# A change to a kernel

A Trainium2 kernel in raw Bass. Each change is traced through the code before it is run; then its result is given, and at the end why.

## The inputs

From the reference program:

~~~python
kernel_name = 'mk_adj_ffn_d2_adj_r2_7bce83'
~~~

The reference program's inputs, by name, type and shape:

~~~text
x: float32 [128, 64, 256]
adj: float32 [128, 64, 64]
nodemask: float32 [128, 64]
L0_gnn_Wqk: float32 [256, 512]
L0_gnn_Wv: float32 [256, 256]
L0_ffn_wg: float32 [256, 8]
L0_ffn_bg: float32 [8]
L0_ffn_w1: float32 [8, 256, 512]
L0_ffn_w3: float32 [8, 256, 512]
L0_ffn_w2: float32 [8, 512, 256]
L1_gnn_W1: float32 [256, 256]
L1_gnn_b1: float32 [256]
L1_gnn_W2: float32 [256, 256]
L1_gnn_b2: float32 [256]
L1_gnn_W3: float32 [256, 256]
L1_gnn_b3: float32 [256]
L1_ffn_Wg: float32 [256, 16]
L1_ffn_bg: float32 [16]
L1_ffn_We: float32 [16, 256, 256]
L1_ffn_be: float32 [16, 256]
~~~

## The kernel

This version passes the check below. Parts that the changes do not touch are left out, as marked.

~~~python
from contextlib import ExitStack
import concourse.bass as bass
# ... lines 3 to 8 stand in the diff
ACT = mybir.ActivationFunctionType
AX = mybir.AxisListType
P = 128
GRAPHS, NODES, D = 128, 64, 256
TOKENS = GRAPHS * NODES
TILES = TOKENS // P
GT = 4
GROUPS = TILES // GT
KD = D // P
E0, F0 = 8, 512
KF = F0 // P
E1 = 16
FG = 6
PART_T0 = (0, FG * GT)
PART_T = (FG * GT, TILES - FG * GT)
HT = max(PART_T)
MOST_PAD = E0 * (P - 1) // P
# ... lines 26 to 31 stand in the diff
ATT_SCALE = 1.0 / float(D) ** 0.5
CONST = {}
_at = 0
# ... lines 35 to 41 stand in the diff
def wait(eng, sem, value):
    if isinstance(value, int) and value <= 0:
        return
    eng.wait_ge(sem, value)
class At:
    def __init__(self, h, parity, shift=0):
        self.n = 2 * h + parity + shift
        self.slot = (parity + shift) % 2
        self.used = h + (parity + shift) // 2
def straight(first, last, body):
    for k in range(first, last):
        body(k // 2, k % 2)
def looped(eng, first, last, body):
    with eng.Fori(first // 2, last // 2, 1) as h:
        body(h, 0)
        body(h, 1)
def program(nc, x, adjT, maskT, wqkT, wv, wg0, bg0, w1, w3, w2, gw, gb, wg1, bg1, we, be, const, out):
    ctx = ExitStack()
    with ctx:
        def sb(name, shape, dt=F32):
            return ctx.enter_context(nc.sbuf_tensor(name, shape, dt))
        def sem(name):
            return ctx.enter_context(nc.semaphore(name))
        def dram(name, rows):
            return nc.dram_tensor(name, [rows, D], F32, kind="Internal").ap()
        x1_dram = dram("x1_dram", TOKENS)
# ... lines 68 to 75 stand in the diff
        wv_sb = sb("wv_sb", [P, KD, D])
# ... lines 77 to 79 left out
        gb_sb = sb("gb_sb", [P, 3, D])
# ... lines 81 to 99 stand in the diff
        tt = c(GT * 2 * D, "p (j a k n) -> p j a k n", j=GT, a=2, k=KD)
        v_sb = c(2 * GT * D, "p (s j n) -> p s j n", s=2, j=GT)
# ... lines 102 to 143 stand in the diff
        rstd1 = sb("rstd1", [P, GT])
# ... lines 145 to 171 left out
        n_end = sb("n_end", [P, E0])
        n_base = sb("n_base", [P, E0])
        tile_e = sb("tile_e", [1, max(PART_ITEMS), E0])
        tile_ef = sb("tile_ef", [1, max(PART_ITEMS)])
# ... lines 176 to 183 stand in the diff
        lg_e = sb("lg_e", [2 * GT, E1])
        lg_k = sb("lg_k", [2 * GT, E1])
# ... lines 186 to 188 left out
        expert = sb("expert", [P, 2, GT], I32)
        bank = [ctx.enter_context(nc.psum_tensor(f"bank{i}", [P, 512], F32)) for i in range(8)]
# ... lines 191 to 195 left out
        wqk_in = sem("wqk_in")
# ... lines 197 to 203 stand in the diff
        x1_out = [sem(f"x1_out{s}") for s in range(2)]
# ... lines 205 to 242 left out
        routed = sem("routed")
        xg_in = [sem(f"xg_in{s}") for s in range(2)]
        slots_copied = sem("slots_copied")
# ... lines 246 to 268 stand in the diff
        mv3_done = sem("mv3_done")
# ... lines 270 to 277 left out
        x3_done = sem("x3_done")
# ... lines 279 to 290 left out
        spread_mm = sem("spread_mm")
# ... lines 292 to 298 stand in the diff
        act_held = sem("act_held")
        dve_held = sem("dve_held")
        pool_held = sem("pool_held")
        EARLY, CONSTS = 3, 10
        SCATTER_FROM = 12
# ... lines 304 to 310 stand in the diff
            return t[ds(g * (GT * P), GT * P), :].rearrange("(j p) n -> p j n", p=P)
        @blk.sync
        def _(sp):
            def load(dst, src, done):
                sp.dma_start(dst, src).then_inc(done, 16)
# ... lines 316 to 330 left out
            def load_x(g):
                wait(sp, x_copied, g.n - 1)
                sp.sem_inc(sp_held, 1)
                wait(sp, xn_done, GT * (g.n - 1))
                sp.dma_start(xin[:, g.slot], tokens4(x, g.n)).then_inc(xin_in[g.slot], 16)
            def store_x1(g):
                sp.wait_ge(x1_done, g.n + 1)
                sp.dma_start(tokens4(x1_dram, g.n), x1[:, g.slot]).then_inc(x1_out[g.slot], 16)
# ... lines 339 to 355 stand in the diff
                        load_x(At(h, par, 2))
                    if prev:
                        store_x1(g0)
                        store_n1(g0)
                return body
# ... lines 361 to 368 left out
            ):
                load(dst, src, consts_in)
            for part, end in enumerate(PART_ITEMS):
                sp.dma_start(xs_dram[part][(end - MOST_PAD) * P:end * P, :].rearrange("(i p) n -> p i n", p=P),
# ... lines 373 to 380 stand in the diff
                wait(sp, xsT_mm, i.n - 1)
                sp.dma_start(xs[:, i.slot], xs_dram[part][ds((i.n - part * FI) * P, P), :]
                             ).then_inc(xs_in[i.slot], 16)
            def store_rows(i, part):
                sp.wait_ge(y_ready, i.n + 1)
                sp.dma_start(ys_dram[part][ds((i.n - part * FI) * P, P), :], y_sb[:, i.slot]
                             ).then_inc(ys_out[i.slot], 16)
            def stage_f(load_part, store_part):
                def body(h, par):
                    load_rows(At(h, par), load_part)
                    store_rows(At(h, par, -4), store_part)
                return body
            def part_scattered(groups, part):
                for s in range(2):
                    sp.wait_ge(scattered[s], (groups // 2) * GT * 2 * 16)
                sp.wait_ge(padded, (part + 1) * E0 * 16)
            for s in range(2):
                sp.wait_ge(x1_out[s], 16 * GROUPS // 2)
# ... lines 399 to 406 stand in the diff
            straight(0, 4, lambda h, par: load_rows(At(h, par), 0))
            straight(4, 6, stage_f(0, 0))
            looped(sp, 6, FI - 1, stage_f(0, 0))
            straight(FI - 1, FI, stage_f(0, 0))
            part_scattered(GROUPS, 1)
            straight(FI, FI + 4, stage_f(1, 0))
            straight(FI + 4, FI + 5, stage_f(1, 1))
# ... lines 414 to 427 stand in the diff
                        load_c(At(h, par, 1))
                        load_adj_c(At(h, par, 1))
                    if prev:
                        store_out(At(h, par, -1))
                return body
            straight(1, 4, stage_c(True, True))
# ... lines 434 to 441 stand in the diff
        def _(pool):
# ... lines 443 to 445 left out
            def rsqrt(g, mv, mv_sem, ve, ve_sem, rstd, rstd_sem):
                pool.wait_ge(mv_sem, g.n + 1)
                pool.tensor_tensor(ve[:, :], mv[:, :, 1], const_of("eps"), ALU.add).then_inc(ve_sem, 1)
                pool.wait_ge(ve_sem, g.n + 1)
                pool.tensor_tensor(rstd[:, :], ve[:, :], const_of("minus_half"), ALU.pow).then_inc(rstd_sem, 1)
            def load_for_scatter(q):
                wait(pool, scattered[q.slot], 2 * GT * 16 * q.used)
                pool.wait_ge(n1_out[q.slot], 16 * (q.used + 1))
# ... lines 454 to 459 left out
            def scatter(q, turn, part):
                if turn == 0:
                    copy_slots(q)
                    pool.wait_ge(slots_copied, q.n + 1)
                    pool.wait_ge(xg_in[q.slot], 16 * (q.used + 1))
                    pool.sem_inc(pool_held, 1)
                for j in SCATTER_TILES[turn]:
                    for c in range(2):
# ... lines 468 to 473 stand in the diff
                    pool.indirect_dma_start(xs_dram[part], IndirectOffsetOnAxis(ap=at, axis=0),
                                            zero[:, :], None).then_inc(padded, 16)
            def stage_a(nxt, prev, scat):
                def body(h, par):
                    if scat:
                        q = At(h - SCATTER_FROM // 2, par)
                        load_for_scatter(At(h - SCATTER_FROM // 2, par, 1)) if scat == 1 else None
                        scatter(q, 0, 0)
                    if nxt:
                        rsqrt(At(h, par, 1), mv1, mv1_done, ve1, ve1_done, rstd1, rstd1_done)
                    if scat:
                        scatter(q, 1, 0)
                    if prev:
                        rsqrt(At(h, par, -1), mv2, mv2_done, ve2, ve2_done, rstd2, rstd2_done)
                    if scat:
                        scatter(q, 2, 0)
# ... lines 490 to 497 stand in the diff
            pad(0)
            straight(SCATTER_FROM, GROUPS - 1, stage_a(True, True, 1))
# ... lines 500 to 502 left out
            pool.wait_ge(routed, 2)
            load_for_scatter(At(FG // 2, 0))
            pad(1)
            def second(more):
# ... lines 507 to 518 stand in the diff
                pool.sem_inc(pool_held, 1)
                copy_slots(g)
                pool.wait_ge(slots_copied, GROUPS + g.n + 1)
                pool.sem_inc(pool_held, 1)
                for j in range(GT):
                    for c in range(2):
                        at = slot_now[:, g.slot, 2 * j + c:2 * j + c + 1].bitcast(U32)
                        pool.indirect_dma_start(yg[:, g.slot, j, c], None, ys_dram[part],
# ... lines 527 to 536 stand in the diff
                rsqrt(g, mv1, mv3_done, ve1, ve3_done, rstd1, rstd3_done)
            def stage_c(nxt2, nxt, cur, prev, part=0):
                def body(h, par):
                    if nxt2:
                        gather_y(At(h, par, 2), part)
                    if nxt:
                        norm2(At(h, par, 1))
                    if prev:
                        gather_be(At(h, par, -1))
                    if cur:
                        rsqrt(At(h, par), mv2, mv4_done, ve2, ve4_done, rstd2, rstd4_done)
                return body
            for s in range(2):
                pool.wait_ge(ys_out[s], 16 * ((FI + 1 - s) // 2))
            for s in range(2):
                pool.wait_ge(scattered[s], 2 * GT * 16 * GROUPS // 2)
# ... lines 553 to 560 stand in the diff
            for s in range(2):
                pool.wait_ge(ys_out[s], 16 * ITEMS // 2)
# ... lines 563 to 567 left out
        def _(act):
            act.wait_ge(early_in, 16 * EARLY)
            for b in range(2):
                act.wait_ge(mp_mm, b + 1)
                act.activation(mp[:, b], bank[b][:, 0:D], ACT.Copy).then_inc(mp_ready, 1)
# ... lines 573 to 609 left out
            def route_exps(part, k):
                act.wait_ge(route_exp, 6 * part + 2 * k + 1)
                act.activation(r_b[:, 0:PART_T[part], :], r_a[:, 0:PART_T[part], :], ACT.Exp
                               ).then_inc(route_exp, 1)
# ... lines 614 to 654 left out
# ... lines 655 to 660 stand in the diff
            def gelu(i):
# ... lines 662 to 683 stand in the diff
                               bank[pair][:, :], ACT.Copy).then_inc(a_ready[layer], 1)
# ... lines 685 to 688 left out
            def copy_n3T(g, pair):
# ... lines 690 to 692 left out
                for b in range(2):
                    ins = act.activation(
# ... lines 695 to 701 left out
            def stage_c(cur, prev):
                def body(h, par):
# ... lines 704 to 729 left out
        def _(pe):
# ... lines 731 to 785 left out
            def route_counts(part):
                pe.wait_ge(both_ready, part + 1)
                wait(pe, logit_ready, (ROUTE_STEPS[3] - 2, GROUPS)[part])
                n = PART_T[part] * E0
                a = both[:, 0:PART_T[part], :].rearrange("p t e -> p (t e)")
                pe.matmul(bank[7][:, 0:n], const_of("ones"), a, start=True, stop=True).then_inc(counts_mm, 1)
            def route_ranks(part):
                pe.wait_ge(counts_read, part + 1)
                n = PART_T[part] * E0
                a = both[:, 0:PART_T[part], :].rearrange("p t e -> p (t e)")
                pe.matmul(bank[7][:, 0:n], const_of("before"), a, start=True, stop=True).then_inc(ranks_mm, 1)
# ... lines 797 to 837 left out
# ... lines 838 to 862 stand in the diff
                for k in range(KF):
# ... lines 864 to 876 stand in the diff
                        h_transposes(At(h, par, -2))
                    if first:
                        rows_transposes(At(h, par))
                    if second:
                        up(At(h, par, -1))
                    if third:
                        down(At(h, par, -2))
# ... lines 884 to 898 stand in the diff
                for pair in range(2):
                    if layer == 0:
                        pe.wait_ge(n2_done, g.n + 1)
                        pe.wait_ge(adjc_in[g.slot], 32 * (g.used + 1))
                        src = n2[:, g.slot]
                        wait(pe, a_ready[2], 2 * (g.n - 1) + pair + 1)
                    else:
                        pe.wait_ge(relu_done[layer - 1], 2 * g.n + pair + 1)
                        src = hrelu
                        pe.wait_ge(a_ready[layer - 1], 2 * g.n + pair + 1)
                    for j in range(2):
                        for k in range(KD):
                            mm = pe.matmul(bank[pair][:, (j * KD + k) * P:(j * KD + k + 1) * P],
# ... lines 912 to 989 left out
        def _(dve):
# ... lines 991 to 1065 left out
            def step(ins):
                steps[0] += 1
                ins.then_inc(route_step, 1)
                dve.wait_ge(route_step, steps[0])
# ... lines 1070 to 1072 left out
            class Route:
                def __init__(self, part):
                    self.part, self.T, self.t0 = part, PART_T[part], PART_T0[part]
                    self.a, self.b, self.c, self.p, self.both = (
                        v[:, 0:self.T, :] for v in (r_a, r_b, r_c, r_p, both))
                    self.pick = [pick[:, c, 0:self.T, :] for c in range(2)]
                    self.k = r_k[:, 0:self.T]
# ... lines 1080 to 1149 left out
                def places(self):
                    n, items = self.T * E0, PART_ITEMS[self.part]
# ... lines 1152 to 1154 left out
                    dve.sem_inc(rank_read, 1)
# ... lines 1156 to 1161 left out
                    step(dve.tensor_tensor(tile_e[:, 0:items, :],
                                           const_of("tile_start", 1)[:, 0:items].unsqueeze(2)
# ... lines 1164 to 1171 stand in the diff
            def stage_a(nxt, cur, prev, route=None):
                def body(h, par):
# ... lines 1174 to 1212 left out
            straight(GROUPS, GROUPS + 1, stage_a(False, False, True))
# ... lines 1214 to 1230 stand in the diff
                ins.then_inc(x2_done, 1)
            def stats_x2(g):
                dve.wait_ge(x2_done, g.n + 1)
                norm_stats(g, x2[:, g.slot], st1, st3_done, mv1, mv3_done, n2_done)
            def norm_x2(g):
                dve.wait_ge(rstd3_done, g.n + 1)
                wait(dve, a_mm[0], 2 * (g.n - 1))
# ... lines 1238 to 1248 stand in the diff
                wait(dve, hsT_mm, i.n - 1)
# ... lines 1250 to 1262 stand in the diff
                        copy_y(At(h, par, -2))
# ... lines 1264 to 1275 stand in the diff
            norm_x2(At(0, 0))
            looped(dve, X2_AT, ITEMS, stage_f(True, True, True))
            straight(ITEMS, ITEMS + 1, stage_f(False, True, True))
            straight(ITEMS + 1, ITEMS + 2, stage_f(False, False, True))
            def add_bias(g, layer):
                for pair in range(2):
# ... lines 1282 to 1285 left out
                    else:
                        wait(dve, x3_done, g.n)
# ... lines 1288 to 1299 left out
            def apply_x3(g):
                dve.wait_ge(rstd4_done, g.n + 1)
                wait(dve, n3T_mm, 2 * g.n)
                for j in range(GT):
                    ins = norm_rows(g, j, n3, x3[:, g.slot], mv2, rstd2)
# ... lines 1305 to 1313 left out
            def graph_gate(g):
# ... lines 1315 to 1333 left out
                dve.sem_inc(spread_done, 1)
            def take_gate(g):
                dve.wait_ge(spread_mm, g.n + 1)
                wait(dve, out_done, g.n - 1)
                wait(dve, beg_in[g.slot], GT * 16 * g.used)
                dve.tensor_copy(gate[:, g.slot], bank[4][:, E1:E1 + GT])
# ... lines 1340 to 1361 stand in the diff
                    if cur:
# ... lines 1363 to 1382 left out
                        apply_x3(g)
# ... lines 1384 to 1392 stand in the diff
            straight(GROUPS - 2, GROUPS - 1, stage_c(True, True, True))
            straight(GROUPS - 1, GROUPS, stage_c(False, True, True))
            straight(GROUPS, GROUPS + 1, stage_c(False, False, True))
def shape_constants():
# ... lines 1397 to 1399 left out
    def put(name, value):
        n, at = CONST[name]
        c[:, at:at + n] = value
# ... lines 1403 to 1406 left out
    put("own_tile", (i[:, None] // 2) == np.arange(GT)[None, :])
    put("rev0", E0 - np.arange(E0))
# ... lines 1409 to 1414 stand in the diff
    put("eps", EPS)
    put("minus_half", -0.5)
# ... lines 1417 to 1428 left out
        return nc.dram_tensor(name, a.shape, mybir.dt.from_np(a.dtype), kind="ExternalInput").ap()
# ... lines 1430 to 1438 left out
        w1=give("in_w1", L0_ffn_w1), w3=give("in_w3", L0_ffn_w3), w2=give("in_w2", L0_ffn_w2),
# ... lines 1440 to 1442 left out
        we=give("in_we", L1_ffn_We), be=give("in_be", L1_ffn_be),
# ... lines 1444 to 1449 left out
~~~

## The check

Each version is built for the chip and then run in the instruction-level simulator with its race detector on. The run must end, and the outputs must be finite and agree with the reference within bounds. A version can fail by a data race, a semaphore race, a deadlock, NaN or inf, wrong values, a read of memory that it has not written, or a refusal by the build. The simulator fills memory that was never written with NaN and refuses most reads of bytes that still belong to an earlier tile.

## Change 1, to the kernel above

~~~diff
--- before.py
+++ after.py
@@ -3,6 +3,7 @@
 from concourse import mybir
 from concourse.bass import IndirectOffsetOnAxis, ds
 F32 = mybir.dt.float32
+F32R = mybir.dt.float32r
 I32 = mybir.dt.int32
 U32 = mybir.dt.uint32
 ALU = mybir.AluOpType
@@ -26,6 +27,8 @@
 PART_ITEMS = tuple(2 * t + MOST_PAD for t in PART_T)
 FI = PART_ITEMS[0]
 ITEMS = sum(PART_ITEMS)
+WEIGHTS = 2 * KD * F0 + KF * D
+LOADS = 2 * E0
 SPARE = E0
 EPS = 1e-5
 JITTER2 = 2.0 * 0.01
@@ -35,7 +38,7 @@
 for _name, _n in (("ident", P), ("before", P), ("ones", P), ("half_of", P), ("own_tile", GT),
                   ("rev0", E0), ("rev1", E1), ("restart0", E0 * PART_T[0]),
                   ("restart1", E0 * PART_T[1]), ("tile_start", max(PART_ITEMS)), ("row", 1),
-                  ("spare0", SPARE), ("spare1", SPARE), ("eps", GT), ("minus_half", GT)):
+                  ("spare0", SPARE), ("spare1", SPARE), ("last0", E0), ("last1", E0), ("eps", GT), ("minus_half", GT)):
     CONST[_name] = (_n, _at)
     _at += _n
 CONST_COLS = _at
@@ -68,8 +71,13 @@
         n1_dram = dram("n1_dram", TOKENS)
         xs_dram = [dram(f"xs_dram{part}", (PART_ITEMS[part] + SPARE) * P) for part in range(2)]
         ys_dram = [dram(f"ys_dram{part}", PART_ITEMS[part] * P) for part in range(2)]
-        big = sb("big", [P, E0 * (2 * KD * F0 + KF * D)])
-        mid = sb("mid", [P, 14336])
+        work = sb("work", [P, 25600])
+        w_hi = sb("w_hi", [P, 2 * WEIGHTS], F32R)
+        w_lo = sb("w_lo", [P, 2 * WEIGHTS], F32R)
+        xsT_hi = sb("xsT_hi", [P, 2, KD * P], F32R)
+        xsT_lo = sb("xsT_lo", [P, 2, KD * P], F32R)
+        hsT_hi = sb("hsT_hi", [P, 2, F0], F32R)
+        hsT_lo = sb("hsT_lo", [P, 2, F0], F32R)
         cst = sb("cst", [P, CONST_COLS])
         mask = sb("mask", [P, TILES])
         mp = sb("mp", [P, KD, D])
@@ -81,19 +89,18 @@
         wg1_sb = sb("wg1_sb", [P, KD, E1])
         bg1_sb = sb("bg1_sb", [2 * GT, E1])
         zero = sb("zero", [P, D])
-        n2 = sb("n2", [P, 2, GT, D])
         def const_of(name, rows=P):
             n, at = CONST[name]
             return cst[0:rows, at:at + n]
         ident = const_of("ident")
         class Carve:
-            def __init__(self, buf):
-                self.buf, self.at = buf, 0
+            def __init__(self, at):
+                self.at = at
             def __call__(self, n, pattern=None, **sizes):
-                part = self.buf[:, self.at:self.at + n]
+                part = work[:, self.at:self.at + n]
                 self.at += n
                 return part.rearrange(pattern, **sizes) if pattern else part
-        c = Carve(mid)
+        c = Carve(0)
         adj_sb = c(2 * GT * P, "p (s j n) -> p s j n", s=2, j=GT)
         xin = c(2 * GT * D, "p (s j n) -> p s j n", s=2, j=GT)
         xn = c(2 * GT * D, "p (s j n) -> p s j n", s=2, j=GT)
@@ -102,42 +109,30 @@
         x1 = c(2 * GT * D, "p (s j n) -> p s j n", s=2, j=GT)
         n1 = c(2 * GT * D, "p (s j n) -> p s j n", s=2, j=GT)
         n1T = c(GT * D, "p (j k n) -> p j k n", j=GT, k=KD)
-        assert c.at <= 14336, c.at
+        stage_a_end = c.at
         wqk_stage = tt.rearrange("p j a k n -> p (j a k n)")[:, 0:4 * D]\
             .rearrange("p (h k n) -> p h k n", h=2, k=KD)
-        c = Carve(big)
-        w13_sb = [c(E0 * KD * F0) for _ in range(2)]
-        w2_sb = c(E0 * KF * D)
-        c = Carve(mid)
-        c(2 * GT * P)
-        x1c = c(2 * GT * D, "p (s j n) -> p s j n", s=2, j=GT)
+        c = Carve(2 * GT * P)
         yg = c(2 * GT * 2 * D, "p (s j c n) -> p s j c n", s=2, j=GT, c=2)
         x2 = c(2 * GT * D, "p (s j n) -> p s j n", s=2, j=GT)
-        c(2 * F0)
-        assert c.at == 9216 + 2 * F0
-        c(2 * F0)
+        n2 = c(2 * GT * D, "p (s j n) -> p s j n", s=2, j=GT)
+        under_f_end = c.at
         hT = c(GT * D, "p (j k n) -> p j k n", j=GT, k=KD)
         hsum = c(GT * D, "p (j n) -> p j n", j=GT)
-        assert c.at <= 14336, c.at
-        c = Carve(mid)
-        c(9216)
+        x3 = c(2 * GT * D, "p (s j n) -> p s j n", s=2, j=GT)
+        n3z = c(GT * KD * 2 * P, "p (j k g n) -> p j k g n", j=GT, k=KD, g=2)
+        we_at = c.at
+        we_sb = c(E1 * KD * D)
+        we_end = c.at
+        beg = c(GT * D, "p (j n) -> p j n", j=GT)
+        outc = c(GT * D, "p (j n) -> p j n", j=GT)
+        assert c.at <= 25600 and stage_a_end <= we_at - KD * F0
+        c = Carve(under_f_end)
         g_sb = c(2 * F0, "p (s n) -> p s n", s=2)
         h_sb = c(2 * F0, "p (s n) -> p s n", s=2)
-        hsT = c(2 * F0, "p (s k n) -> p s k n", s=2, k=KF)
+        xs = c(2 * D, "p (s n) -> p s n", s=2)
         y_sb = c(2 * D, "p (s n) -> p s n", s=2)
-        xs = c(2 * D, "p (s n) -> p s n", s=2)
-        xsT = c(2 * D, "p (s k n) -> p s k n", s=2, k=KD)
-        assert c.at <= 14336, c.at
-        c = Carve(big)
-        we_sb = c(E1 * KD * D)
-        hrelu = c(GT * D, "p (j n) -> p j n", j=GT)
-        x3 = c(2 * GT * D, "p (s j n) -> p s j n", s=2, j=GT)
-        n3 = c(GT * D, "p (j n) -> p j n", j=GT)
-        n3z = c(GT * KD * 2 * P, "p (j k g n) -> p j k g n", j=GT, k=KD, g=2)
-        beg = c(2 * GT * D, "p (s j n) -> p s j n", s=2, j=GT)
-        ysum = c(GT * D, "p (j n) -> p j n", j=GT)
-        outc = c(2 * GT * D, "p (s j n) -> p s j n", s=2, j=GT)
-        assert c.at <= 24576, c.at
+        w_raw = [Carve(at)(KD * F0) for at in (we_at - KD * F0, we_end, we_end + KD * F0)]
         st1 = sb("st1", [P, GT, 6])
         mv1 = sb("mv1", [P, GT, 2])
         ve1 = sb("ve1", [P, GT])
@@ -176,8 +171,13 @@
         pad_f = sb("pad_f", [P, E0])
         pad_ok = sb("pad_ok", [P, E0])
         pad_i = sb("pad_i", [P, 2, E0], I32)
-        expert_of = sb("expert_of", [1, ITEMS], I32)
+        tile_i = sb("tile_i", [1, max(PART_ITEMS)], I32)
+        load_of = sb("load_of", [1, ITEMS], I32)
+        ring_of = sb("ring_of", [1, ITEMS], I32)
+        used_at = sb("used_at", [1, LOADS], I32)
+        n_used = sb("n_used", [1, E0])
         xg = sb("xg", [P, 2, GT, D])
+        hrelu, n3 = xg[:, 0], xg[:, 1]
         slot_now = sb("slot_now", [P, 2, GT * 2], I32)
         m_T = sb("m_T", [P, KD, GT, 2])
         lg = sb("lg", [2 * GT, E1])
@@ -197,7 +197,10 @@
         zeroed = sem("zeroed")
         mp_mm = sem("mp_mm")
         mp_ready = sem("mp_ready")
-        experts_in = sem("experts_in")
+        raw_in = [sem(f"raw_in{w}") for w in range(3)]
+        hi_in = [sem(f"hi_in{w}") for w in range(3)]
+        lo_done = sem("lo_done")
+        w_ready = sem("w_ready")
         rows_zeroed = sem("rows_zeroed")
         xin_in = [sem(f"xin_in{s}") for s in range(2)]
         adj_in = [sem(f"adj_in{s}") for s in range(2)]
@@ -246,23 +249,25 @@
         scattered = [sem(f"scattered{s}") for s in range(2)]
         xs_in = [sem(f"xs_in{s}") for s in range(2)]
         xsT_mm = sem("xsT_mm")
+        xsT_hi_ready = sem("xsT_hi_ready")
         xsT_ready = sem("xsT_ready")
         w1_mm = sem("w1_mm")
         w3_mm = sem("w3_mm")
         gelu_done = sem("gelu_done")
         h_done = sem("h_done")
         hsT_mm = sem("hsT_mm")
+        hsT_hi_ready = sem("hsT_hi_ready")
         hsT_ready = sem("hsT_ready")
         y_mm = sem("y_mm")
         y_ready = sem("y_ready")
         ys_out = [sem(f"ys_out{s}") for s in range(2)]
         we_in = sem("we_in")
         n3z_zeroed = sem("n3z_zeroed")
-        x1c_in = [sem(f"x1c_in{s}") for s in range(2)]
+        x2_in = [sem(f"x2_in{s}") for s in range(2)]
         adjc_in = [sem(f"adjc_in{s}") for s in range(2)]
         yg_in = [sem(f"yg_in{s}") for s in range(2)]
         beg_in = [sem(f"beg_in{s}") for s in range(2)]
-        out_out = [sem(f"out_out{s}") for s in range(2)]
+        out_out = sem("out_out")
         half_sum = sem("half_sum")
         x2_done = sem("x2_done")
         st3_done = sem("st3_done")
@@ -292,7 +297,6 @@
         expert_ready = sem("expert_ready")
         out_mm = sem("out_mm")
         ysum_done = sem("ysum_done")
-        ygate_done = sem("ygate_done")
         out_done = sem("out_done")
         sp_held = sem("sp_held")
         pe_held = sem("pe_held")
@@ -304,7 +308,6 @@
         SCATTER_TILES = ((0,), (1, 2), (3,))
         ROUTE_STEPS = (8, 9, 10, 11)
         X2_AT = FI + 41
-        ROUTE_F_STEPS = (2, 3, 4, 5)
         GATE_STEPS, EXP_AFTER = 10, 3
         blk = ctx.enter_context(nc.Block())
         def tokens4(t, g):
@@ -339,17 +342,9 @@
             def store_n1(g):
                 sp.wait_ge(n1_done, g.n + 1)
                 sp.dma_start(tokens4(n1_dram, g.n), n1[:, g.slot]).then_inc(n1_out[g.slot], 16)
-            def load_expert(e):
-                for w_sb, w in ((w13_sb[0], w1), (w13_sb[1], w3), (w2_sb, w2)):
-                    n = KD * F0
-                    sp.dma_start(w_sb[:, ds(e * n, n)].rearrange("p (k n) -> p k n", n=w.shape[2]),
-                                 w[ds(e, 1), :, :].rearrange("e (k p) n -> p (e k) n", p=P)
-                                 ).then_inc(experts_in, 16)
-            def stage_a(nxt2, nxt, prev, expert=False):
+            def stage_a(nxt2, nxt, prev):
                 def body(h, par):
                     g1, g0 = At(h, par, 1), At(h, par, -1)
-                    if expert:
-                        load_expert(2 * h + par - 2)
                     if nxt:
                         load_adj(g1, adj_in, tt_mm, GT * (g1.n - 1))
                     if nxt2:
@@ -373,8 +368,7 @@
                              zero[:, :].unsqueeze(1).to_broadcast([P, MOST_PAD, D])).then_inc(rows_zeroed, 16)
             straight(0, 1, stage_a(True, True, False))
             straight(1, 2, stage_a(True, True, True))
-            looped(sp, 2, 2 + E0, stage_a(True, True, True, True))
-            looped(sp, 2 + E0, GROUPS - 2, stage_a(True, True, True))
+            looped(sp, 2, GROUPS - 2, stage_a(True, True, True))
             straight(GROUPS - 2, GROUPS - 1, stage_a(False, True, True))
             straight(GROUPS - 1, GROUPS + 1, stage_a(False, False, True))
             def load_rows(i, part):
@@ -399,8 +393,8 @@
                 sp.wait_ge(n1_out[s], 16 * GROUPS // 2)
             sp.wait_ge(n1T_mm, 2 * GROUPS)
             def load_c(g):
-                wait(sp, x2_done, g.n - 1)
-                sp.dma_start(x1c[:, g.slot], tokens4(x1_dram, g.n)).then_inc(x1c_in[g.slot], 16)
+                wait(sp, x3_done, g.n - 1)
+                sp.dma_start(x2[:, g.slot], tokens4(x1_dram, g.n)).then_inc(x2_in[g.slot], 16)
             def load_adj_c(g):
                 load_adj(g, adjc_in, a_mm[2], 2 * (g.n - 1))
             part_scattered(FG, 0)
@@ -414,14 +408,13 @@
             for par in range(2):
                 load_c(At(0, par))
                 load_adj_c(At(0, par))
+            sp.dma_start(we_sb.rearrange("p (e k n) -> p e k n", e=E1, k=KD),
+                         we.rearrange("e (k p) n -> p e k n", p=P)).then_inc(we_in, 16)
             looped(sp, FI + 5, ITEMS, stage_f(1, 1))
             straight(ITEMS, ITEMS + 4, lambda h, par: store_rows(At(h, par, -4), 1))
-            sp.wait_ge(y_mm, ITEMS)
-            sp.dma_start(we_sb.rearrange("p (e k n) -> p e k n", e=E1, k=KD),
-                         we.rearrange("e (k p) n -> p e k n", p=P)).then_inc(we_in, 16)
             def store_out(g):
                 sp.wait_ge(out_done, g.n + 1)
-                sp.dma_start(tokens4(out, g.n), outc[:, g.slot]).then_inc(out_out[g.slot], 16)
+                sp.dma_start(tokens4(out, g.n), outc).then_inc(out_out, 16)
             def stage_c(nxt, prev):
                 def body(h, par):
                     if nxt:
@@ -434,8 +427,8 @@
             looped(sp, 4, GROUPS - 2, stage_c(True, True))
             straight(GROUPS - 2, GROUPS - 1, stage_c(True, True))
             straight(GROUPS - 1, GROUPS + 1, stage_c(False, True))
+            sp.wait_ge(out_out, 16 * GROUPS)
             for s in range(2):
-                sp.wait_ge(out_out[s], 16 * GROUPS // 2)
                 sp.wait_ge(n1_out[s], 16 * GROUPS // 2)
                 sp.wait_ge(ys_out[s], 16 * ITEMS // 2)
         @blk.gpsimd
@@ -468,6 +461,38 @@
                         at = slot_now[:, q.slot, 2 * j + c:2 * j + c + 1].bitcast(U32)
                         pool.indirect_dma_start(xs_dram[part], IndirectOffsetOnAxis(ap=at, axis=0),
                                                 xg[:, q.slot, j], None).then_inc(scattered[q.slot], 16)
+            def matrix(w, e):
+                src = (w1, w3, w2)[w]
+                return src[ds(e, 1), :, :].rearrange("e (k p) n -> p (e k) n", p=P)
+            def as_rows(part, w):
+                return part.rearrange("p (k n) -> p k n", n=(F0, F0, D)[w])
+            def load_raw(e):
+                for w in range(3):
+                    pool.dma_start(as_rows(w_raw[w], w), matrix(w, e)).then_inc(raw_in[w], 16)
+            def in_ring(t, w, slot):
+                at = slot * WEIGHTS + w * KD * F0
+                return t[:, at:at + KD * F0]
+            def load_hi(e, slot):
+                for w in range(3):
+                    pool.dma_start(as_rows(in_ring(w_hi, w, slot), w), matrix(w, e)).then_inc(hi_in[w], 16)
+            def split(q, slot, w):
+                pool.wait_ge(raw_in[w], 16 * (q + 1))
+                pool.wait_ge(hi_in[w], 16 * (q + 1))
+                pool.sem_inc(pool_held, 1)
+                pool.tensor_tensor(in_ring(w_lo, w, slot), w_raw[w], in_ring(w_hi, w, slot).bitcast(F32),
+                                   ALU.subtract).then_inc(lo_done, 1)
+                if w == 2:
+                    pool.wait_ge(lo_done, 3 * (q + 1))
+                    pool.sem_inc(w_ready, 1)
+            def prepare(q, e, slot, more=True):
+                used = pool.value_load(used_at[0:1, ds(q - 2, 1)], min_val=1, max_val=ITEMS + 1)
+                pool.wait_ge(y_mm, used)
+                pool.sem_inc(pool_held, 1)
+                load_hi(e, slot)
+                for w in range(3):
+                    split(q, slot, w)
+                if more:
+                    load_raw(e + 1 if isinstance(e, int) and e < E0 - 1 else 0 if isinstance(e, int) else e + 1)
             def pad(part):
                 for e in range(E0):
                     at = pad_i[:, part, e:e + 1].bitcast(U32)
@@ -490,8 +515,15 @@
                 return body
             straight(-1, 0, stage_a(True, False, 0))
             straight(0, 1, stage_a(True, False, 0))
-            straight(1, 4, stage_a(True, True, 0))
-            looped(pool, 4, SCATTER_FROM, stage_a(True, True, 0))
+            for e in range(2):
+                load_raw(e)
+                load_hi(e, e)
+                for w in range(3):
+                    straight(1 + 3 * e + w, 2 + 3 * e + w, stage_a(True, True, 0))
+                    split(e, e, w)
+            load_raw(2)
+            straight(7, 8, stage_a(True, True, 0))
+            looped(pool, 8, SCATTER_FROM, stage_a(True, True, 0))
             pool.wait_ge(routed, 1)
             pool.wait_ge(rows_zeroed, 2 * 16)
             load_for_scatter(At(0, 0))
@@ -507,12 +539,23 @@
                 def body(h, par):
                     if more:
                         load_for_scatter(At(h, par, 1))
-                    for third in range(3):
-                        scatter(At(h, par), third, 1)
+                    for turn in range(3):
+                        scatter(At(h, par), turn, 1)
                 return body
-            looped(pool, FG, GROUPS - 2, second(True))
-            straight(GROUPS - 2, GROUPS - 1, second(True))
-            straight(GROUPS - 1, GROUPS, second(False))
+            for q in range(2, 2 + (GROUPS - FG) // 2):
+                g = FG + 2 * (q - 2)
+                straight(g, g + 1, second(True))
+                straight(g + 1, g + 2, second(g + 2 < GROUPS))
+                prepare(q, q, q % 2)
+            for q in range(2 + (GROUPS - FG) // 2, E0):
+                prepare(q, q, q % 2)
+            with pool.Fori(E0 // 2, E0 - 1, 1) as h:
+                prepare(2 * h, 2 * h - E0, 0)
+                prepare(2 * h + 1, 2 * h + 1 - E0, 1)
+            prepare(LOADS - 2, E0 - 2, 0)
+            prepare(LOADS - 1, E0 - 1, 1, more=False)
+            pool.wait_ge(w_ready, LOADS)
+            pool.memset(n3z.rearrange("p j k g n -> p (j k g n)"), 0.0).then_inc(n3z_zeroed, 1)
             def gather_y(g, part):
                 wait(pool, x2_done, g.n - 1)
                 pool.wait_ge(slots_copied, GROUPS + g.n)
@@ -527,10 +570,10 @@
                                                 IndirectOffsetOnAxis(ap=at, axis=0)).then_inc(yg_in[g.slot], 16)
             def gather_be(g):
                 pool.wait_ge(expert_ready, g.n + 1)
-                wait(pool, out_done, g.n - 1)
+                wait(pool, out_done, g.n)
                 pool.sem_inc(pool_held, 1)
                 for j in range(GT):
-                    pool.indirect_dma_start(beg[:, g.slot, j], None, be,
+                    pool.indirect_dma_start(beg[:, j], None, be,
                                             IndirectOffsetOnAxis(ap=expert[:, g.slot, j:j + 1].bitcast(U32),
                                                                  axis=0)).then_inc(beg_in[g.slot], 16)
             def norm2(g):
@@ -553,8 +596,6 @@
             for par in range(2):
                 gather_y(At(0, par), 0)
             norm2(At(0, 0))
-            pool.wait_ge(y_mm, ITEMS)
-            pool.memset(n3z.rearrange("p j k g n -> p (j k g n)"), 0.0).then_inc(n3z_zeroed, 1)
             straight(0, 1, stage_c(True, True, True, False))
             straight(1, 4, stage_c(True, True, True, True))
             assert FG == 4 + 2
@@ -655,6 +696,8 @@
             straight(GROUPS - 1, GROUPS, stage_a(False, True, True, True))
             straight(GROUPS, GROUPS + 1, stage_a(False, False, True, True))
             straight(GROUPS + 1, GROUPS + 2, stage_a(False, False, False, True))
+            for k in range(3):
+                route_exps(1, k)
             for s in range(2):
                 act.wait_ge(x1_out[s], 16 * GROUPS // 2)
                 act.wait_ge(n1_out[s], 16 * GROUPS // 2)
@@ -662,22 +705,31 @@
                 act.wait_ge(w1_mm, i.n + 1)
                 wait(act, h_done, i.n - 1)
                 act.activation(g_sb[:, i.slot], bank[2 + i.slot][:, :], ACT.Gelu).then_inc(gelu_done, 1)
-            def copy_hsT(i):
+            def hi_h(i):
                 act.wait_ge(hsT_mm, i.n + 1)
-                wait(act, y_mm, i.n - 1)
-                act.activation(hsT[:, i.slot].rearrange("p k n -> p (k n)"), bank[0][:, :], ACT.Copy
-                               ).then_inc(hsT_ready, 1)
-            def stage_f(h, par):
-                copy_hsT(At(h, par, -2))
-                gelu(At(h, par, -1))
-            straight(1, 2, lambda h, par: gelu(At(h, par, -1)))
-            for k in range(2, 6):
-                straight(k, k + 1, stage_f)
-                if k in ROUTE_F_STEPS[0:3]:
-                    route_exps(1, ROUTE_F_STEPS.index(k))
-            looped(act, 6, ITEMS, stage_f)
-            straight(ITEMS, ITEMS + 1, stage_f)
-            straight(ITEMS + 1, ITEMS + 2, lambda h, par: copy_hsT(At(h, par, -2)))
+                wait(act, y_mm, i.n)
+                act.activation(hsT_hi[:, i.slot], bank[0][:, :], ACT.Copy).then_inc(hsT_hi_ready, 1)
+            def hi_x(i):
+                act.wait_ge(xsT_mm, i.n + 1)
+                wait(act, w3_mm, i.n - 1)
+                act.activation(xsT_hi[:, i.slot], bank[1][:, 0:D], ACT.Copy).then_inc(xsT_hi_ready, 1)
+            def stage_f(first, second, third):
+                def body(h, par):
+                    if third:
+                        hi_h(At(h, par, -2))
+                    if first:
+                        hi_x(At(h, par))
+                    if second:
+                        gelu(At(h, par, -1))
+                return body
+            straight(0, 1, stage_f(True, False, False))
+            straight(1, 2, stage_f(True, True, False))
+            straight(2, 4, stage_f(True, True, True))
+            looped(act, 4, ITEMS, stage_f(True, True, True))
+            straight(ITEMS, ITEMS + 1, stage_f(False, True, True))
+            straight(ITEMS + 1, ITEMS + 2, stage_f(False, False, True))
+            for s in range(2):
+                act.wait_ge(scattered[s], 2 * GT * 16 * GROUPS // 2)
             def copy_a(g, layer, pair):
                 act.wait_ge(a_mm[layer], 2 * g.n + pair + 1)
                 act.activation(hT[:, 2 * pair:2 * pair + 2].rearrange("p j k n -> p (j k n)"),
@@ -838,25 +890,33 @@
             straight(GROUPS - 1, GROUPS, stage_a(False, True, True, True))
             straight(GROUPS, GROUPS + 1, stage_a(False, False, True, True))
             straight(GROUPS + 1, GROUPS + 2, stage_a(False, False, False, True))
-            pe.wait_ge(experts_in, 3 * E0 * 16)
-            pe.wait_ge(routed, 1)
+            route_counts(1)
+            route_ranks(1)
+            pe.wait_ge(routed, 2)
+            pe.sem_inc(y_mm, 1)
             def rows_transposes(i):
                 pe.wait_ge(xs_in[i.slot], 16 * (i.used + 1))
                 wait(pe, xsT_ready, i.n)
                 for k in range(KD):
                     mm = pe.transpose(bank[1][:, k * P:(k + 1) * P], xs[:, i.slot, k * P:(k + 1) * P], ident)
                 mm.then_inc(xsT_mm, 1)
+            def three_passes(to, hi, lo, w_columns, depth):
+                n = to.shape[1]
+                for a, w in ((hi, w_hi), (hi, w_lo), (lo, w_hi)):
+                    for k in range(depth):
+                        mm = pe.matmul(to, a[:, k * P:(k + 1) * P], w[:, ds(w_columns + k * n, n)],
+                                       start=(a is hi and w is w_hi and k == 0),
+                                       stop=(a is lo and k == depth - 1))
+                return mm
             def up(i):
-                e = pe.value_load(expert_of[0:1, ds(i.n, 1)], min_val=0, max_val=E0 - 1)
+                load = pe.value_load(load_of[0:1, ds(i.n, 1)], min_val=1, max_val=LOADS)
+                ring = pe.value_load(ring_of[0:1, ds(i.n, 1)], min_val=0, max_val=1)
+                pe.wait_ge(w_ready, load)
                 pe.wait_ge(xsT_ready, i.n + 1)
                 wait(pe, h_done, i.n - 1)
                 for w, done in ((0, w1_mm), (1, w3_mm)):
-                    for k in range(KD):
-                        mm = pe.matmul(bank[2 + 2 * w + i.slot][:, :], xsT[:, i.slot, k],
-                                       w13_sb[w][:, ds(e * (KD * F0) + k * F0, F0)],
-                                       start=(k == 0), stop=(k == KD - 1))
-                    mm.then_inc(done, 1)
-                return e
+                    three_passes(bank[2 + 2 * w + i.slot][:, :], xsT_hi[:, i.slot], xsT_lo[:, i.slot],
+                                 ring * WEIGHTS + w * KD * F0, KD).then_inc(done, 1)
             def h_transposes(i):
                 pe.wait_ge(h_done, i.n + 1)
                 wait(pe, hsT_ready, i.n)
@@ -864,13 +924,11 @@
                     mm = pe.transpose(bank[0][:, k * P:(k + 1) * P], h_sb[:, i.slot, k * P:(k + 1) * P], ident)
                 mm.then_inc(hsT_mm, 1)
             def down(i):
-                e = pe.value_load(expert_of[0:1, ds(i.n, 1)], min_val=0, max_val=E0 - 1)
+                ring = pe.value_load(ring_of[0:1, ds(i.n, 1)], min_val=0, max_val=1)
                 pe.wait_ge(hsT_ready, i.n + 1)
                 wait(pe, y_ready, i.n)
-                for k in range(KF):
-                    mm = pe.matmul(bank[6][:, 0:D], hsT[:, i.slot, k],
-                                   w2_sb[:, ds(e * (KF * D) + k * D, D)], start=(k == 0), stop=(k == KF - 1))
-                mm.then_inc(y_mm, 1)
+                three_passes(bank[6][:, 0:D], hsT_hi[:, i.slot], hsT_lo[:, i.slot],
+                             ring * WEIGHTS + 2 * KD * F0, KF).then_inc(y_mm, 1)
             def stage_f(first, second, third):
                 def body(h, par):
                     if third:
@@ -884,15 +942,8 @@
                 return body
             straight(0, 1, stage_f(True, False, False))
             straight(1, 2, stage_f(True, True, False))
-            straight(2, 5, stage_f(True, True, True))
-            straight(5, 6, stage_f(True, True, True))
-            route_counts(1)
-            straight(6, 7, stage_f(True, True, True))
-            route_ranks(1)
-            straight(7, 8, stage_f(True, True, True))
-            looped(pe, 8, FI - 1 - 20, stage_f(True, True, True))
-            pe.wait_ge(routed, 2)
-            looped(pe, FI - 1 - 20, ITEMS, stage_f(True, True, True))
+            straight(2, 4, stage_f(True, True, True))
+            looped(pe, 4, ITEMS, stage_f(True, True, True))
             straight(ITEMS, ITEMS + 1, stage_f(False, True, True))
             straight(ITEMS + 1, ITEMS + 2, stage_f(False, False, True))
             def times_adj(g, layer):
@@ -1164,8 +1215,15 @@
                                            .to_broadcast([1, items, E0]),
                                            n_end[0:1, :].unsqueeze(1).to_broadcast([1, items, E0]), ALU.is_ge))
                     step(dve.tensor_reduce(tile_ef[:, 0:items], tile_e[:, 0:items, :], AX.X, ALU.add))
-                    dve.tensor_scalar(expert_of[:, self.part * FI:self.part * FI + items], tile_ef[:, 0:items],
-                                      float(E0 - 1), None, ALU.min).then_inc(routed, 1)
+                    at = self.part * FI
+                    step(dve.tensor_scalar(load_of[:, at:at + items], tile_ef[:, 0:items], float(E0 - 1),
+                                           float(self.part * E0 + 1), ALU.min, ALU.add))
+                    step(dve.tensor_scalar(tile_i[:, 0:items], tile_ef[:, 0:items], float(E0 - 1), None, ALU.min))
+                    step(dve.tensor_scalar(ring_of[:, at:at + items], tile_i[:, 0:items], 1, None,
+                                           ALU.bitwise_and))
+                    step(dve.tensor_scalar(n_used[:, :], n_end[0:1, :], 1.0 / P, float(at + 1), ALU.mult, ALU.add))
+                    dve.tensor_tensor(used_at[:, self.part * E0:(self.part + 1) * E0], n_used[:, :],
+                                      const_of(f"last{self.part}", 1), ALU.max).then_inc(routed, 1)
                 def piece(self, k):
                     (self.scores, lambda: self.choice(0), lambda: self.choice(1), self.counts, self.places)[k]()
             route0, route1 = Route(0), Route(1)
@@ -1214,17 +1272,17 @@
             for s in range(2):
                 dve.wait_ge(x1_out[s], 16 * GROUPS // 2)
                 dve.wait_ge(n1_out[s], 16 * GROUPS // 2)
-            dve.wait_ge(routed, 1)
+            for k in range(5):
+                route1.piece(k)
             def add_x2(g):
-                dve.wait_ge(x1c_in[g.slot], 16 * (g.used + 1))
+                dve.wait_ge(x2_in[g.slot], 16 * (g.used + 1))
                 dve.wait_ge(yg_in[g.slot], 2 * GT * 16 * (g.used + 1))
-                wait(dve, x3_done, g.n - 1)
                 for c in range(2):
                     for j in range(GT):
                         ins = dve.scalar_tensor_tensor(
                             out=x2[:, g.slot, j], in0=yg[:, g.slot, j, c],
                             scalar=weight[:, ds(g.n * GT + j, 1), c],
-                            in1=(x1c if c == 0 else x2)[:, g.slot, j], op0=ALU.mult, op1=ALU.add)
+                            in1=x2[:, g.slot, j], op0=ALU.mult, op1=ALU.add)
                     if c == 0:
                         ins.then_inc(half_sum, 1)
                         dve.wait_ge(half_sum, g.n + 1)
@@ -1238,11 +1296,14 @@
                 for j in range(GT):
                     ins = norm_rows(g, j, n2[:, g.slot], x2[:, g.slot], mv1, rstd1)
                 ins.then_inc(n2_done, 1)
-            def copy_xsT(i):
-                dve.wait_ge(xsT_mm, i.n + 1)
-                wait(dve, w3_mm, i.n - 1)
-                dve.tensor_copy(xsT[:, i.slot].rearrange("p k n -> p (k n)"), bank[1][:, 0:D]
-                                ).then_inc(xsT_ready, 1)
+            def lo_x(i):
+                dve.wait_ge(xsT_hi_ready, i.n + 1)
+                dve.tensor_tensor(xsT_lo[:, i.slot], bank[1][:, 0:D], xsT_hi[:, i.slot].bitcast(F32),
+                                  ALU.subtract).then_inc(xsT_ready, 1)
+            def lo_h(i):
+                dve.wait_ge(hsT_hi_ready, i.n + 1)
+                dve.tensor_tensor(hsT_lo[:, i.slot], bank[0][:, :], hsT_hi[:, i.slot].bitcast(F32),
+                                  ALU.subtract).then_inc(hsT_ready, 1)
             def mul_h(i):
                 dve.wait_ge(gelu_done, i.n + 1)
                 dve.wait_ge(w3_mm, i.n + 1)
@@ -1250,13 +1311,15 @@
                 dve.tensor_tensor(h_sb[:, i.slot], bank[4 + i.slot][:, :], g_sb[:, i.slot], ALU.mult
                                   ).then_inc(h_done, 1)
             def copy_y(i):
-                dve.wait_ge(y_mm, i.n + 1)
+                dve.wait_ge(y_mm, i.n + 2)
                 wait(dve, ys_out[i.slot], 16 * i.used)
                 dve.tensor_copy(y_sb[:, i.slot], bank[6][:, 0:D]).then_inc(y_ready, 1)
             def stage_f(first, second, third):
                 def body(h, par):
+                    if third:
+                        lo_h(At(h, par, -2))
                     if first:
-                        copy_xsT(At(h, par))
+                        lo_x(At(h, par))
                     if second:
                         mul_h(At(h, par, -1))
                     if third:
@@ -1264,12 +1327,7 @@
                 return body
             straight(0, 1, stage_f(True, False, False))
             straight(1, 2, stage_f(True, True, False))
-            for k in range(2, 8):
-                straight(k, k + 1, stage_f(True, True, True))
-                if k in ROUTE_F_STEPS:
-                    route1.piece(ROUTE_F_STEPS.index(k))
-                elif k == ROUTE_F_STEPS[-1] + 1:
-                    route1.piece(4)
+            straight(2, 8, stage_f(True, True, True))
             looped(dve, 8, X2_AT, stage_f(True, True, True))
             add_x2(At(0, 0))
             stats_x2(At(0, 0))
@@ -1340,22 +1398,19 @@
                 dve.tensor_copy(expert[:, g.slot], bank[4][:, E1 + GT:E1 + 2 * GT]).then_inc(expert_ready, 1)
             def finish(g):
                 dve.wait_ge(beg_in[g.slot], GT * 16 * (g.used + 1))
-                wait(dve, ygate_done, g.n)
+                wait(dve, out_out, 16 * g.n)
                 for pair in range(2):
                     dve.wait_ge(out_mm, 2 * g.n + pair + 1)
-                    dve.tensor_tensor(ysum[:, 2 * pair:2 * pair + 2].rearrange("p j n -> p (j n)"),
+                    dve.tensor_tensor(outc[:, 2 * pair:2 * pair + 2].rearrange("p j n -> p (j n)"),
                                       bank[6 + pair][:, :],
-                                      beg[:, g.slot, 2 * pair:2 * pair + 2].rearrange("p j n -> p (j n)"),
+                                      beg[:, 2 * pair:2 * pair + 2].rearrange("p j n -> p (j n)"),
                                       ALU.add).then_inc(ysum_done, 1)
                 dve.wait_ge(ysum_done, 2 * g.n + 2)
-                wait(dve, out_out[g.slot], 16 * g.used)
                 for j in range(GT):
-                    ins = dve.scalar_tensor_tensor(out=outc[:, g.slot, j], in0=ysum[:, j],
+                    ins = dve.scalar_tensor_tensor(out=outc[:, j], in0=outc[:, j],
                                                    scalar=gate[:, g.slot, j:j + 1], in1=x3[:, g.slot, j],
                                                    op0=ALU.mult, op1=ALU.add)
                 ins.then_inc(out_done, 1)
-                dve.wait_ge(out_done, g.n + 1)
-                dve.sem_inc(ygate_done, 1)
             def stage_c(nxt, cur, prev):
                 def body(h, par):
                     g1, g, gp = (At(h, par, d) for d in (1, 0, -1))
@@ -1384,9 +1439,10 @@
                     if prev:
                         finish(gp)
                 return body
-            dve.wait_ge(y_mm, ITEMS)
+            dve.wait_ge(w_ready, LOADS)
             for s in range(2):
                 dve.wait_ge(ys_out[s], 16 * ITEMS // 2)
+                dve.wait_ge(scattered[s], 2 * GT * 16 * GROUPS // 2)
             straight(0, 1, stage_c(True, True, False))
             straight(1, 4, stage_c(True, True, True))
             looped(dve, 4, GROUPS - 2, stage_c(True, True, True))
@@ -1409,6 +1465,7 @@
     put("rev1", E1 - np.arange(E1))
     for part in range(2):
         put(f"restart{part}", np.arange(E0 * PART_T[part]) % PART_T[part] != 0)
+        put(f"last{part}", (np.arange(E0) == E0 - 1) * (1 + sum(PART_ITEMS[0:part + 1])))
         put(f"spare{part}", P * (PART_ITEMS[part] + np.arange(SPARE))[None, :] + i[:, None])
     put("tile_start", P * np.arange(max(PART_ITEMS)))
     put("row", i[:, None])
~~~

### Trace

1. Hunks in order.
   - F32R, WEIGHTS, LOADS and constants last0/last1 are added.
   - `big`/`mid` become `work`, `w_hi`, `w_lo`, `xsT_hi/lo` and `hsT_hi/lo`. The carving is redone, `n2` moves into it, and `hrelu`/`n3` sit in `xg`.
   - `expert_of` becomes `load_of`, `ring_of` and `used_at`. Semaphores raw_in, hi_in, lo_done and w_ready are added, plus hi_ready ones.
   - SP drops expert loads, loads x1 straight into `x2`, and loads `we_sb` early. The output becomes single buffered.
   - Pool gains `load_raw`, `load_hi`, `split` and `prepare`, and moves the n3z memset.
   - ACT writes the hi halves and DVE the lo halves. PE multiplies in three passes and routing of part 1 moves ahead of stage F.
   - DVE `places` writes the new tables. `add_x2`, `finish` and the waits before stage C change.

2. Sizes. WEIGHTS = 2·2·512 + 4·256 = 3072. Old: big 98304 B, mid 57344 B, n2 8192 B, sum 163840 B. New: work 102400, w_hi + w_lo 49152, xsT pair 4096, hsT pair 8192, sum 163840 B. Only small tables grow, by around a kilobyte. The complete total has left-out lines, so it cannot be formed.

3. Carving. 1024, yg to 5120, x2 to 7168, n2 to 9216, hT to 10240, hsum to 11264, x3 to 13312, n3z to 15360 = we_at, we to 23552, beg to 24576, outc to 25600. The assert holds if stage_a_end ≤ 14336, the bound the old assert gave. Raw buffers lie at 14336..15360 and 23552..25600, clear of stage A and of F's buffers 9216..12288. The early `we_sb` load touches 15360..23552 only, free in F. The first raw buffer shares n3z's tail, and the memset follows `pool.wait_ge(w_ready, LOADS)`, so it is closed.

4. Is the casting load legal? F32 to F32R is a cast, and the Trainium skill's DMA page allows casts only from GpSimd. `load_hi` is issued on pool, so it is. `split` uses SBUF operands only, legal for Pool. `lo_x` and `lo_h` take one PSUM input each, legal for DVE.

5. Semaphore reuse in the weight ring. `split` waits raw_in[w] and hi_in[w] at 16(q+1) before the next load on either is issued, and `load_raw` follows the wait on lo_done 3(q+1). No increments from different loads mix. q=0, 1 fill slots 0, 1; q=8 loads expert 0 of part 1 into slot 0; q=15 loads expert 7 into slot 1. The slot is e & 1 in `ring_of`, consistent.

6. Offsets in y_mm. `pe.sem_inc(y_mm, 1)` adds one. `copy_y` waits n+2 and `hi_h` waits i.n, which means down(i−2) complete. Bank 0 is rewritten after hsT_ready i.n, when both ACT and DVE have read it; the DVE read follows hsT_hi_ready. Bank 1 is the same by xsT_ready. These close.

7. Tables. load = expert + 8·part + 1, matching w_ready after load q = load−1. used_at[e] = n_end/P + at + 1, and last0 raises expert 7's to FI + 1. So the ring slot is not overwritten before its readers end.

8. Can PE wait for a load that waits for PE? Body order is up(k−1) then down(k−2). With at least one item per expert, up of expert e+2's first item runs after the down of expert e's last item. An expert with zero items would stall this, but about 6144 assignments over 8 experts make that unlikely. Not the deciding place.

9. Scatter of part 1. The Python loop runs q = 2..6 between pairs of groups 6..15. prepare(6) waits for part 0's expert 4, which needs only part 0 rows. SP waits part 1 scatters only after its FI part 0 loads. Progress holds.

10. Now Pool's order after the scatters. prepare(7), the Fori for q = 8..13, prepare(14), prepare(15), then `pool.wait_ge(w_ready, LOADS)`, the memset, and only then
   `for par in range(2): gather_y(At(0, par), 0)`.
   Before the change, gather_y(0) stood behind part 0's ys_out and not behind part 1's progress. Does anything need that gather earlier?

11. DVE. MOST_PAD = 1016 // 128 = 7; PART_T = (24, 40); FI = 48 + 7 = 55; PART_ITEMS[1] = 87; ITEMS = 142; X2_AT = 55 + 41 = 96, unchanged. The stream is
   `looped(dve, 8, X2_AT, stage_f(True, True, True))` then `add_x2(At(0, 0))`.
   `add_x2` waits `dve.wait_ge(yg_in[g.slot], 2 * GT * 16 * (g.used + 1))`, i.e. yg_in[0] ≥ 128. Only gather_y increments it. So DVE stops after iteration 95 until Pool has reached gather_y(0).

12. What can PE reach with DVE stopped? DVE has done lo_h(93), lo_x(95), mul_h(94), copy_y(93). down(93) can complete, giving y_mm = 94 + 1 = 95. down(94) needs hsT_ready ≥ 95, which is lo_h(94), in DVE's iteration 96 behind add_x2. So y_mm stays at 95.

13. What does Pool need? prepare(15) reads used_at[13], part 1's expert 5: n_end[5]/128 + 55 + 1. Part 1 holds 40·128·2 = 10240 assignments, 1280 per expert on average, 10 to 11 items each. Experts 0..5 take about 63 items, so it waits for y_mm ≥ about 119. prepare(14) reads used_at[12], about 53 + 56 = 109, and prepare(13) about 98, both already past 95. Escape requires the first six experts to fill at most 39 items of roughly 84, a strong skew towards experts 6 and 7.

14. Close the cycle. DVE waits yg_in from Pool; Pool waits y_mm from PE; PE waits hsT_ready from DVE. No other stream increments these: SP loads rows and x2, ACT only waits on one of them, y_mm. SP's `load_c(At(0, par))` stands before its later loop and does satisfy x2_in, so yg_in is what holds DVE.

15. Remaining places. `finish` accumulates in outc after `out_out` 16·n, and beg is refilled after out_done g.n, so both close. `hrelu, n3 = xg` is guarded by the scattered waits on ACT and DVE. `bitwise_and` works on int32 tile_i; how the builder encodes its immediate is not shown, a minor doubt.

16. Weighing. The ring protocol is sound, but moving all loads before gather_y while X2_AT stays at 96 makes a three-engine cycle in any near-balanced routing, on every schedule. No race or bad value is found before it. The forecast is a hang in stage F near item 96.

Verdict before the run: it deadlocks (chance of passing: 10 in 100).

### Result

The version deadlocked.

~~~text
DeadlockException: Deadlock detected!
simulate(): machine quiescent with 17 timeline(s) still parked — deadlock:
  core 0 I-1479: parked on SemWait { wait: SyncWait { sync_type: semaphore, id: 181, ant_name: Some("y_mm"), wait_mode: sem_ge_reg, wait_value: None, wait_reg: Some("Pool_tmp_load_used_at_1463") }, receive_overhead_ns: 8 }
  core 0 I-2828: parked on SemWait { wait: SyncWait { sync_type: semaphore, id: 178, ant_name: Some("hsT_mm"), wait_mode: sem_ge_reg, wait_value: None, wait_reg: Some("Activation_tmp_2810") }, receive_overhead_ns: 4 }
  core 0 I-4597: parked on SemWait { wait: SyncWait { sync_type: semaphore, id: 180, ant_name: Some("hsT_ready"), wait_mode: sem_ge_reg, wait_value: None, wait_reg: Some("PE_tmp_4494") }, receive_overhead_ns: 12 }
  core 0 I-8254: parked on SemWait { wait: SyncWait { sync_type: semaphore, id: 191, ant_name: Some("yg_in0"), wait_mode: sem_ge_imm, wait_value: Some(128), wait_reg: None }, receive_overhead_ns: 7 }
[cut]
~~~

## Trying a fix

Steps 10 to 14 found this fault. In the message Pool is parked on `y_mm` through `used_at`, PE on `hsT_ready`, Activation on `hsT_mm`, and the 128 belongs to `yg_in0`, the wait in `add_x2(At(0, 0))`; the other timelines are cut.

~~~diff
--- before.py
+++ after.py
@@ -1330,10 +1330,10 @@
             straight(2, 8, stage_f(True, True, True))
             looped(dve, 8, X2_AT, stage_f(True, True, True))
+            looped(dve, X2_AT, ITEMS, stage_f(True, True, True))
+            straight(ITEMS, ITEMS + 1, stage_f(False, True, True))
+            straight(ITEMS + 1, ITEMS + 2, stage_f(False, False, True))
             add_x2(At(0, 0))
             stats_x2(At(0, 0))
             norm_x2(At(0, 0))
-            looped(dve, X2_AT, ITEMS, stage_f(True, True, True))
-            straight(ITEMS, ITEMS + 1, stage_f(False, True, True))
-            straight(ITEMS + 1, ITEMS + 2, stage_f(False, False, True))
             def add_bias(g, layer):
                 for pair in range(2):
~~~

DVE now finishes every item before it needs `yg_in` or `rstd3_done`, so `y_mm` reaches every `used_at` value, Pool ends its loads and then gathers. Moving only Pool's gather would leave `norm_x2` waiting for Pool. No count or buffer changes, and `x2`, `yg` and `n2` lie outside stage F's buffers. The risk is a fault in stage C, which the hang hid: single `beg` and `outc`, `hrelu` and `n3` in `xg`, and left-out lines there. Chance of passing: 82 in 100.

The patched version passed the check.

The run confirms that DVE's wait on `yg_in` in the middle of stage F closed the cycle, and that stage C hid no second fault. It says nothing about other routings, and the patched version was not run on a chip. The patch cures the fault. It gives up the overlap of group 0's `add_x2`, `stats_x2` and `norm_x2` with stage F. Pool's order is another place: `gather_y(At(0, par), 0)` before the later loads, with only `norm_x2` behind stage F. It would have to stay behind load q = 8: `up(55)` waits for that load and stands before `down(54)`, whose rows the gather waits for through `ys_out`.

## Why change 1 failed

The rule comes from the code: each engine meets its waits in program order, so an increment that one engine waits for must not stand, in its producer's order, behind a wait that only work after the first engine's wait can satisfy, directly or through other engines.

Before the change all experts' weights were loaded during stage A. Pool's first gathers then waited for part 0's rows and the scatters, and its `pool.wait_ge(y_mm, ITEMS)` stood after `norm2(At(0, 0))`. So DVE's stop in the middle of stage F always had an answer.

A chip would hang too (not run): the Trainium skill's "Debugging Trainium Hangs" lists unsatisfiable semaphore waits as a cause.

The trace in hindsight. Steps 10 to 14 decided it, and they hold: Pool's order, the unchanged X2_AT, the count at which PE stops and the count that the last load needs. Recounted, the sizes, carve offsets, FI = 55, ITEMS = 142 and loads 8 to 13 in the Fori all agree.

Step 8 and the skew caveat of step 13 guessed at the routing; the result settles that the skew did not occur. Step 2 rested partly on left-out lines, and the build's success settles the space. The patched version keeps the `bitwise_and` line of step 15 and got right values, which settles that doubt.

To carry over. When a producer's waits on consumer progress are placed ahead of another job of the same queue, compute how far the consumer gets before it needs that job, and compare it with the largest count those waits ask for.
